# A change to a kernel

A Trainium2 kernel in raw Bass. Each change is traced through the code before it is run; then its result is given, and at the end why.

## The inputs

The reference program's inputs, by name, type and shape:

~~~text
x: float32 [4, 256, 128]
ctx_1024: float32 [4, 512, 128]
mask_Bx1xSxS2_ik1: int32 [4, 1, 256, 512]
L0_xattn_W_out: float32 [128, 128]
L0_xattn_b_out: float32 [128]
L0_ffn_gate_w: float32 [8, 128]
L0_ffn_gate_bias: float32 [8]
L0_ffn_w1: float32 [8, 256, 128]
L0_ffn_w2: float32 [8, 128, 256]
L0_ffn_w3: float32 [8, 256, 128]
L0_ffn_sw1: float32 [256, 128]
L0_ffn_sw2: float32 [128, 256]
L0_ffn_sw3: float32 [256, 128]
~~~

## The kernel

This version passes the check below. Parts that the changes do not touch are left out, as marked.

~~~python
from contextlib import ExitStack
import numpy as np
import concourse.bass as bass
from concourse import mybir
F32 = mybir.dt.float32
BF16 = mybir.dt.bfloat16
I32 = mybir.dt.int32
U32 = mybir.dt.uint32
F32R = mybir.dt.float32r
ALU = mybir.AluOpType
ACT = mybir.ActivationFunctionType
AX = mybir.AxisListType
P = 128
B, SQ, D, SK = 4, 256, 128, 512
HEADS, DH = 16, 8
GH = 4
GROUPS = HEADS // GH
STEPS = B * GROUPS
KT = SK // P
QT = SQ // P
TOK = B * SQ
TT = TOK // P
E, INTER, TOPK = 8, 256, 2
MT = INTER // P
HALF = 512
NHALF = TOK // HALF
HT = HALF // P
EPS = 1e-5
MASKED = -99957650920014020608.0
SCALE = 1.0 / float(np.sqrt(DH))
LOWEST = -3.0e38
MINUS_ONES = 0xBF80BF80
K_PARTS = [0, 0, 0, 1, 1, 2]
Q_PARTS = [0, 1, 2, 0, 1, 0]
SLOTS = len(K_PARTS)
SHIFT_ROW = 64
SUM_ROW = DH
C_ID, C_MEAN, C_ONE, C_LT = 0, P, 2 * P, 3 * P
C_W = 3 * P + E * E
EARLY = 4
UNITS = [(e, h) for h in range(NHALF) for e in range(EARLY)] + [(e, h) for e in range(EARLY, E + 1) for h in range(NHALF)]
LAG = 2
W_SLOTS = 5
def routed(v):
    return sum(e > 0 for e, _ in UNITS[:v])
def split_behind(v):
    e = W_SLOTS + (v - EARLY - 2) // 2
    return e if v > EARLY and (v - EARLY) % 2 == 0 and e <= E else None
def last_unit(e):
    return max(v for v, (f, _) in enumerate(UNITS) if f == e)
def build(nc, xT, ctxT, ctx, mask, wo, bo, gateT, gbias, ffn, cst, outT, comb):
    with ExitStack() as st:
        def sb(name, shape, dt=F32):
            return st.enter_context(nc.sbuf_tensor(name, shape, dt))
        def sem(name):
            return st.enter_context(nc.semaphore(name))
        def sems(name, n=2):
            return [sem(f"{name}{i}") for i in range(n)]
# ... lines 59 to 85 left out
        prob = [sb(f"prob{i}", [P, KT, GH, SQ]) for i in range(2)]
# ... lines 87 to 110 left out
        w_raw = [sb(f"w_raw{i}", [P, 3 * INTER]) for i in range(2)]
        w_p = [[sb(f"w_p{i}_{r}", [P, 3 * INTER], F32R)[:] for r in range(2)] for i in range(W_SLOTS - 2)]
        words = k_st[0][:].rearrange("p h k -> p (h k)").bitcast(F32R)
        w_p += [[words[:, 3 * INTER * (2 * i + r):3 * INTER * (2 * i + r + 1)] for r in range(2)] for i in range(2)]
        g_p = [[sb(f"g_p{i}_{r}", [P, MT, HALF], F32R) for r in range(2)] for i in range(2)]
        def reuse(i):
            return prob[0][:, i].rearrange("p j q -> p (j q)")
        sil = [reuse(0), reuse(1)]
        gat = [reuse(2), reuse(3)]
        cb = [prob[1][:, i, 0:HALF // SQ].rearrange("p j q -> p (j q)") for i in range(3)]
        ps = st.enter_context(nc.psum_tensor("ps", [P, 8, 512], F32))
        MAXB, PVB, MISC = 4, 6, 7
        H3 = [2, 4]
        def H1(v):
            return 0 if v else MAXB
        YB = 6
        cst_in, x0_in, x_in, k0_in, k_in, v_in, m0_in, m_in, wo_in, gate_in = [
            sem(n) for n in "cst_in x0_in x_in k0_in k_in v_in m0_in m_in wo_in gate_in".split()]
        k_stacked, q_stacked, shift_in = sems("k_stacked"), sems("q_stacked"), sems("shift_in")
# ... lines 130 to 138 left out
        rstd_ok, diag_ok, norm_ok = sems("rstd_ok"), sems("diag_ok"), sems("norm_ok")
        xh_ok, xl_ok = sem("xh_ok"), sem("xl_ok")
        lg_ok, r_chain, ex_in, ex_ok, cw_ok, cwT_ok = (
            sem("lg_ok"), sem("r_chain"), sem("ex_in"), sem("ex_ok"), sem("cw_ok"), sem("cwT_ok"))
        comb_out = sem("comb_out")
        cb_in = sems("cb_in", 3)
        w_in = sems("w_in")
        wh_ok, wl_ok = sem("wh_ok"), sem("wl_ok")
        h1_ok, h3_ok, sil_ok, scaled_ok = sem("h1_ok"), sem("h3_ok"), sem("sil_ok"), sem("scaled_ok")
        gat_ok, gh_ok, gl_ok, y_ok, ot_ok, out_done = (
            sem("gat_ok"), sem("gh_ok"), sem("gl_ok"), sem("y_ok"), sem("ot_ok"), sem("out_done"))
        def misc_ops(n, u, place):
            b, g = divmod(n, GROUPS)
            at = (g, u, place)
            ops = []
            if (u, place) == (1, "a") and n + 1 < STEPS:
                ops.append(("shift", n + 1))
            if b + 1 < B:
                ops += {(0, 0, "b"): [("mean1", b + 1)], (0, 2, "a"): [("var1", b + 1)],
                        (0, 3, "b"): [("bc1", b + 1)]}.get(at, [])
            if b:
                ops += {(1, 0, "a"): [("oT", b - 1)], (1, 0, "b"): [("wout", b - 1)], (1, 2, "a"): [("mean2", b - 1)],
                        (1, 3, "a"): [("var2", b - 1)], (2, 0, "b"): [("bc2", b - 1)],
                        (2, 2, "a"): [("gate", b - 1)]}.get(at, [])
            if (n, u, place) == CWT0:
                ops.append(("cwT", 0))
            return ops
        ROUTE0 = (GROUPS * 3 + 2, 0)
        CWT0 = (GROUPS * 3 + 3, 0, "b")
        VALUES_AT = {0: (0, 1), 1: (2, 3)}
        TURN_AT = 3
        SPLIT_AT = [(6, 2), (7, 0), (14, 0), (14, 2), (15, 0)]
        misc_all = [("mean1", 0), ("var1", 0), ("bc1", 0), ("shift", 0)]
        for n in range(STEPS):
            for u in range(KT):
                misc_all += misc_ops(n, u, "a") + misc_ops(n, u, "b")
        misc_all += [(w, B - 1) for w in ("oT", "wout", "mean2", "var2", "bc2", "gate")] + [("cwT", 1)]
        misc_at = {op: i for i, op in enumerate(misc_all)}
        block = st.enter_context(nc.Block())
        @block.sync
        def _(sp):
            sp.dma_start(xt[:, 0:SQ], xT[:, 0:SQ]).then_inc(x0_in, 16)
            sp.dma_start(cs[:], cst).then_inc(cst_in, 16)
            sp.dma_start(mask_i[:, 0:QT, :], mask[0:SQ].rearrange("(t p) k -> p t k", p=P)).then_inc(m0_in, 16)
            def stack(b):
                i = b % 2
                if b >= 2:
                    sp.wait_ge(scored, KT * GROUPS * (b - 1))
                else:
                    sp.wait_ge(stack_zero[i], 2)
                sp.wait_ge(kp_ok, b + 1)
                for s, part in enumerate(K_PARTS):
                    sp.dma_start(k_st[i][DH * s:DH * s + DH, :, :], k_part[:, part, :]).then_inc(k_stacked[i], 16)
                sp.wait_ge(qp_ok, b + 1)
                for s, part in enumerate(Q_PARTS):
                    sp.dma_start(q_st[i][DH * s:DH * s + DH, :, :], q_part[:, part, :]).then_inc(q_stacked[i], 16)
# ... lines 195 to 207 left out
            def load_w(e):
                sp.wait_ge(wl_ok, e - 1)
                sp.dma_start(w_raw[e % 2][:], ffn[e]).then_inc(w_in[e % 2], 16)
            def load_cb(v):
                e, h = UNITS[v]
                k = routed(v)
                if k >= 3:
                    sp.wait_ge(scaled_ok, k - 2)
                sp.dma_start(cb[k % 3], comb[e - 1:e, HALF * h:HALF * (h + 1)].broadcast_to([P, HALF])
                             ).then_inc(cb_in[k % 3], 16)
            def store_comb(h):
                sp.wait_ge(cwT_ok, h + 1)
                sp.dma_start(comb[:, HALF * h:HALF * (h + 1)].rearrange("e (t p) -> e t p", p=P), cwT[:]
                             ).then_inc(comb_out, 16)
                sp.wait_ge(comb_out, 16 * (h + 1))
# ... lines 223 to 239 left out
        def _(act):
            act.dma_start(kT[:, 0, :], ctxT[0]).then_inc(k0_in, 16)
            def square(i, b):
                act.wait_ge(dif_ok[i], b + 1)
                nc.scalar.activation(sq[i][:], dif[i][:], ACT.Square).then_inc(sq_ok[i], 1)
            square(0, 0)
            for first in (x0_in, cst_in, k0_in, m0_in):
                act.wait_ge(first, 16)
            act.dma_start(vN[:], ctx.rearrange("(t p) d -> p t d", p=P)).then_inc(v_in, 16)
            act.dma_start(kT[:, 1:, :], ctxT[1:].rearrange("b d k -> d b k")).then_inc(k_in, 16)
            act.dma_start(wo_sb[:], wo).then_inc(wo_in, 16)
            act.dma_start(bo_sb[:], bo).then_inc(wo_in, 16)
            act.dma_start(gate_sb[:], gateT).then_inc(gate_in, 16)
            act.dma_start(gb_sb[:], gbias.broadcast_to([P, E])).then_inc(gate_in, 16)
            def shift_row(n):
                b, g = divmod(n, GROUPS)
                act.wait_ge(misc_written, misc_at["shift", n] + 1)
                if n >= 2:
                    act.wait_ge(shift_in[n % 2], 16 * (n // 2))
                nc.scalar.copy(s_row[:, n % 2, :], ps[0:3 * GH, MISC, 0:SQ // 2].bitcast(BF16)).then_inc(srow_ok, 1)
                act.wait_ge(srow_ok, n + 1)
                if g == 0 and b >= 2:
                    act.wait_ge(scored, KT * GROUPS * (b - 1))
                if n == 0:
                    act.wait_ge(stack_zero[0], 2)
                if n == GROUPS:
                    act.wait_ge(stack_zero[1], 2)
                act.dma_start(q_st[b % 2][SHIFT_ROW:SHIFT_ROW + 3, GH * g:GH * g + GH, :], s_row[:, n % 2, :]
                              ).then_inc(shift_in[n % 2], 16)
            def pv_copy(n):
                act.wait_ge(pv_ok, n + 1)
                if n:
                    act.wait_ge(pvt_ok, n)
                nc.scalar.copy(pv_sb[:], ps[:, PVB, 0:SQ]).then_inc(pv_copied, 1)
            def oT_copy(b):
                act.wait_ge(misc_written, misc_at["oT", b] + 1)
                nc.scalar.copy(oT[:], ps[:, MISC, 0:SQ]).then_inc(oT_ok, 1)
            def cwT_copy(h):
                act.wait_ge(misc_written, misc_at["cwT", h] + 1)
                if h:
                    act.wait_ge(comb_out, 16 * h)
                nc.scalar.copy(cwT[:], ps[0:E * HT, MISC, 0:P]).then_inc(cwT_ok, 1)
            def route_exp(h):
                act.wait_ge(ex_in, h + 1)
                nc.scalar.activation(ex[:], ex[:], ACT.Exp).then_inc(ex_ok, 1)
            def x_high(b):
                act.wait_ge(norm_ok[1], b + 1)
                c = slice(SQ * b, SQ * (b + 1))
                nc.scalar.copy(xn2_p[0][:, c], xn2[:, c]).then_inc(xh_ok, 1)
            def w_high(e):
                act.wait_ge(w_in[e % 2], 16 * (e // 2 + 1))
                if e == 3:
                    act.wait_ge(scored, KT * GROUPS * (B - 1))
                if e >= W_SLOTS:
                    act.wait_ge(y_ok, last_unit(e - W_SLOTS) + 1)
                nc.scalar.copy(w_p[e % W_SLOTS][0], w_raw[e % 2][:]).then_inc(wh_ok, 1)
            def misc_use(what, i):
                if what == "shift":
                    shift_row(i)
                if what == "mean1":
                    square(0, i)
                if what == "mean2":
                    square(1, i)
                if what == "oT":
                    oT_copy(i)
                if what == "cwT":
                    cwT_copy(i)
            shift_row(0)
            for n in range(STEPS):
                for u in range(KT):
                    act.wait_ge(scored, KT * n + u + 1)
                    if n >= 2 and u == 0:
                        act.wait_ge(pv_ok, n - 1)
                    bank = 2 * (u % 2)
                    nc.scalar.activation(prob[n % 2][:, u].rearrange("p j q -> p (j q)"),
                                         ps[:, bank:bank + 2, :].rearrange("p a q -> p (a q)"),
                                         ACT.Exp, scale=SCALE).then_inc(exp_ok, 1)
# ... lines 317 to 326 left out
            def silu(v):
                act.wait_ge(h1_ok, v + 1)
                if v >= 2:
                    act.wait_ge(gat_ok, v - 1)
                nc.scalar.activation(sil[v % 2], ps[:, H1(v):H1(v) + MT, :].rearrange("p m t -> p (m t)"),
                                     ACT.Silu).then_inc(sil_ok, 1)
            def gate_high(v):
                act.wait_ge(gat_ok, v + 1)
                if v >= 2:
                    act.wait_ge(y_ok, v - 1)
                nc.scalar.copy(g_p[v % 2][0][:].rearrange("p m t -> p (m t)"), gat[v % 2]).then_inc(gh_ok, 1)
            pv_copy(STEPS - 1)
            silu(0)
            oT_copy(B - 1)
            silu(1)
            square(1, B - 1)
            gate_high(0)
            silu(2)
            x_high(B - 1)
            route_exp(1)
            gate_high(1)
            silu(3)
            gate_high(2)
            cwT_copy(1)
            silu(4)
            gate_high(3)
            for v in range(5, len(UNITS)):
                silu(v)
                gate_high(v - 1)
                if split_behind(v):
                    w_high(split_behind(v))
            gate_high(len(UNITS) - 1)
        @block.gpsimd
        def _(pool):
            G = nc.gpsimd
            G.memset(mhalf[:], -0.5).then_inc(v_zero, 1)
            G.memset(k_st[0][:].bitcast(U32), 0).then_inc(stack_zero[0], 1)
            pool.wait_ge(stack_zero[0], 2)
            G.memset(k_st[0][SHIFT_ROW:SHIFT_ROW + 3, :, :].bitcast(U32), MINUS_ONES).then_inc(ones_ok[0], 1)
            pool.wait_ge(ones_ok[0], 1)
            pool.wait_ge(v_zero, 1)
            def power(i, b):
                pool.wait_ge(var_ok[i], b + 1)
                G.tensor_tensor(rstd[i][:], vareps[i][:], mhalf[:], ALU.pow).then_inc(rstd_ok[i], 1)
            def split_q(b):
                pool.wait_ge(norm_ok[0], b + 1)
                pool.wait_ge(q_stacked[(b - 1) % 2], 16 * SLOTS * ((b - 1) // 2 + 1))
                G.tensor_copy(q_part[:, 0, :], qn[:]).then_inc(qp_chain, 1)
                pool.wait_ge(qp_chain, 3 * b + 1)
                G.tensor_tensor(q_rest[:], qn[:], q_part[:, 0, :], ALU.subtract).then_inc(qp_chain, 1)
                pool.wait_ge(qp_chain, 3 * b + 2)
                G.tensor_copy(q_part[:, 1, :], q_rest[:]).then_inc(qp_chain, 1)
                pool.wait_ge(qp_chain, 3 * b + 3)
                G.tensor_tensor(q_part[:, 2, :], q_rest[:], q_part[:, 1, :], ALU.subtract).then_inc(qp_ok, 1)
            def split_k(b):
                if b == 1:
                    pool.wait_ge(k_in, 16)
                pool.wait_ge(k_stacked[(b - 1) % 2], 16 * SLOTS * ((b - 1) // 2 + 1))
                G.tensor_copy(k_part[:, 0, :], kT[:, b, :]).then_inc(kp_chain, 1)
                pool.wait_ge(kp_chain, 3 * b + 1)
                G.tensor_tensor(k_rest[:], kT[:, b, :], k_part[:, 0, :], ALU.subtract).then_inc(kp_chain, 1)
                pool.wait_ge(kp_chain, 3 * b + 2)
                G.tensor_copy(k_part[:, 1, :], k_rest[:]).then_inc(kp_chain, 1)
                pool.wait_ge(kp_chain, 3 * b + 3)
                G.tensor_tensor(k_part[:, 2, :], k_rest[:], k_part[:, 1, :], ALU.subtract).then_inc(kp_ok, 1)
            def shift_parts(n):
                i = n % 2
                pool.wait_ge(max_taken, QT * GH * (n + 1))
                if n >= 2:
                    pool.wait_ge(srow_ok, n - 1)
                G.tensor_copy(s_part[:, i, :, 0, :], rmax[:, i]).then_inc(sp_chain, 1)
                pool.wait_ge(sp_chain, 3 * n + 1)
                G.tensor_tensor(s_rest[:], rmax[:, i], s_part[:, i, :, 0, :], ALU.subtract).then_inc(sp_chain, 1)
                pool.wait_ge(sp_chain, 3 * n + 2)
                G.tensor_copy(s_part[:, i, :, 1, :], s_rest[:]).then_inc(sp_chain, 1)
                pool.wait_ge(sp_chain, 3 * n + 3)
                G.tensor_tensor(s_part[:, i, :, 2, :], s_rest[:], s_part[:, i, :, 1, :],
                                ALU.subtract).then_inc(sp_ok, 1)
            def place_v(n):
                b, g = divmod(n, GROUPS)
                if n >= GROUPS:
                    pool.wait_ge(pv_ok, n - GROUPS + 1)
                G.tensor_copy(
                    v_st[:, g, :, :, 0:DH],
                    vN[:, KT * b:KT * b + KT, GH * DH * g:GH * DH * (g + 1)].rearrange("p t (j d) -> p t j d", d=DH)
                ).then_inc(v_placed, 1)
            def split_x(b):
                pool.wait_ge(norm_ok[1], b + 1)
                c = slice(SQ * b, SQ * (b + 1))
                G.tensor_copy(xn2_p[0][:, c], xn2[:, c]).then_inc(xh_ok, 1)
                pool.wait_ge(xh_ok, b + 1)
                G.tensor_tensor(xn2_p[1][:, c], xn2[:, c], xn2_p[0][:, c].bitcast(F32), ALU.subtract).then_inc(xl_ok, 1)
            def w_low(e):
                pool.wait_ge(wh_ok, e + 1)
                i = e % W_SLOTS
                G.tensor_tensor(w_p[i][1], w_raw[e % 2][:], w_p[i][0].bitcast(F32), ALU.subtract).then_inc(wl_ok, 1)
            power(0, 0)
            G.memset(v_st[:], 0.0).then_inc(v_zero, 1)
            pool.wait_ge(v_zero, 2)
            G.memset(v_st[:, :, :, :, SUM_ROW:SUM_ROW + 1], 1.0).then_inc(v_zero, 1)
            G.memset(k_st[1][:].bitcast(U32), 0).then_inc(stack_zero[1], 1)
            pool.wait_ge(stack_zero[1], 2)
            G.memset(k_st[1][SHIFT_ROW:SHIFT_ROW + 3, :, :].bitcast(U32), MINUS_ONES).then_inc(ones_ok[1], 1)
            pool.wait_ge(ones_ok[1], 1)
            pool.wait_ge(v_zero, 3)
            shift_parts(0)
            pool.wait_ge(v_in, 16)
            for n in range(GROUPS):
                place_v(n)
            split_k(1)
            shift_parts(1)
            for n in range(STEPS):
                b, g = divmod(n, GROUPS)
                for u in range(KT):
                    for what, i in misc_ops(n, u, "a"):
                        if what == "var1":
                            power(0, i)
                        if what == "var2":
                            power(1, i)
                    if u == 3 and n + 2 < STEPS:
                        shift_parts(n + 2)
                    for what, i in misc_ops(n, u, "b"):
                        if what == "bc1":
                            split_q(i)
                        if what == "bc2":
                            split_x(i)
                    if u == 2 and n and n + GROUPS - 1 < STEPS:
                        place_v(n + GROUPS - 1)
                    if g == 3 and u == 3 and b + 2 < B:
                        split_k(b + 2)
                    if (n, u) in SPLIT_AT:
                        w_low(SPLIT_AT.index((n, u)))
            def scale(v):
                k = routed(v)
                pool.wait_ge(cb_in[k % 3], 16 * (k // 3 + 1))
                pool.wait_ge(sil_ok, v + 1)
                s = sil[v % 2].rearrange("p (m t) -> p m t", m=MT)
                G.tensor_tensor(s, s, cb[k % 3].unsqueeze(1).broadcast_to([P, MT, HALF]), ALU.mult
                                ).then_inc(scaled_ok, 1)
            scale(1)
            power(1, B - 1)
            scale(2)
            scale(3)
            for v in range(EARLY + 1, len(UNITS)):
                scale(v)
                if split_behind(v):
                    w_low(split_behind(v))
        @block.vector
        def _(dve):
            V = nc.vector
            def norm_dif(i, b):
                src = (xt, x1)[i]
                dve.wait_ge(misc_written, misc_at[f"mean{i + 1}", b] + 1)
                if i == 1:
                    dve.wait_ge(x1_ok, b + 1)
                V.tensor_tensor(dif[i][:], src[:, SQ * b:SQ * (b + 1)], ps[:, MISC, 0:SQ],
                                ALU.subtract).then_inc(dif_ok[i], 1)
            def norm_var(i, b):
                dve.wait_ge(misc_written, misc_at[f"var{i + 1}", b] + 1)
                V.tensor_scalar(vareps[i][:], ps[:, MISC, 0:QT], EPS, None, ALU.add).then_inc(var_ok[i], 1)
            def norm_diag(i, b):
                dve.wait_ge(rstd_ok[i], b + 1)
                for t in range(QT):
                    ins = V.tensor_scalar(diag[i][:, t, :], ident, rstd[i][:, t:t + 1], None, ALU.mult)
                ins.then_inc(diag_ok[i], 1)
            def norm_out(i, b):
                dve.wait_ge(misc_written, misc_at[f"bc{i + 1}", b] + 1)
                if i == 0 and b:
                    dve.wait_ge(qp_ok, b)
                out = (qn[:], xn2[:, SQ * b:SQ * (b + 1)])[i]
                V.tensor_tensor(out, dif[i][:], ps[:, MISC, 0:SQ], ALU.mult).then_inc(norm_ok[i], 1)
            def masks(b):
                dve.wait_ge((m0_in, m_in)[b % 2], 16 * (b // 2 + 1))
                i = b % 2
                V.tensor_scalar(mask_b[:, QT * b:QT * (b + 1), :], mask_i[:, QT * i:QT * (i + 1), :], 0.0, MASKED,
                                ALU.is_equal, ALU.mult).then_inc(mask_ok, 1)
            def row_max(n, j, tiles=range(QT)):
                b = n // GROUPS
                if n >= 2 and j == 0 and tiles[0] == 0:
                    dve.wait_ge(sp_ok, n - 1)
                for t in tiles:
                    dve.wait_ge(max_scored, QT * (GH * n + j) + t + 1)
                    V.tensor_tensor_reduce(out=junk[:, t, :], in0=ps[:, MAXB + t, :], in1=mask_b[:, QT * b + t, :],
                                           scale=1.0, scalar=LOWEST, op0=ALU.add, op1=ALU.max,
                                           accum_out=rmax[:, n % 2, t, j:j + 1]).then_inc(max_taken, 1)
            def normalize(n):
                b, g = divmod(n, GROUPS)
                dve.wait_ge(pvt_ok, n + 1)
                o = ps[:, PVB, SQ:2 * SQ].rearrange("p (t j d) -> p t j d", t=QT, j=GH)
                V.reciprocal(rsum[:], o[:, :, :, SUM_ROW]).then_inc(rsum_ok, 1)
                dve.wait_ge(rsum_ok, n + 1)
                if g == 0 and b:
                    dve.wait_ge(misc_written, misc_at["oT", b - 1] + 1)
                V.tensor_tensor(o_nat[:, :, GH * g:GH * (g + 1), :], o[:, :, :, 0:DH],
                                rsum[:].unsqueeze(3).broadcast_to([P, QT, GH, DH]), ALU.mult).then_inc(on_ok, 1)
            def residual(b):
                dve.wait_ge(misc_written, misc_at["wout", b] + 1)
                if b == 0:
                    dve.wait_ge(wo_in, 32)
                V.scalar_tensor_tensor(out=x1[:, SQ * b:SQ * (b + 1)], in0=ps[:, MISC, 0:SQ], scalar=bo_sb[:, 0:1],
                                       in1=xt[:, SQ * b:SQ * (b + 1)], op0=ALU.add, op1=ALU.add).then_inc(x1_ok, 1)
            def gate_copy(b):
                dve.wait_ge(misc_written, misc_at["gate", b] + 1)
                V.tensor_copy(lg[:, QT * b:QT * (b + 1), :],
                              ps[:, MISC, 0:QT * E].rearrange("p (t e) -> p t e", e=E)).then_inc(lg_ok, 1)
            def misc_use(what, i):
                if what in ("mean1", "mean2"):
                    norm_dif(int(what[-1]) - 1, i)
                if what in ("var1", "var2"):
                    norm_var(int(what[-1]) - 1, i)
                if what in ("bc1", "bc2"):
                    norm_out(int(what[-1]) - 1, i)
                if what == "wout":
                    residual(i)
                if what == "gate":
                    gate_copy(i)
            def split(part, rest, src, chain, done):
                V.tensor_copy(part[:, 0, :], src).then_inc(chain, 1)
                dve.wait_ge(chain, 1)
                V.tensor_tensor(rest[:], src, part[:, 0, :], ALU.subtract).then_inc(chain, 1)
                dve.wait_ge(chain, 2)
                V.tensor_copy(part[:, 1, :], rest[:]).then_inc(chain, 1)
                dve.wait_ge(chain, 3)
                V.tensor_tensor(part[:, 2, :], rest[:], part[:, 1, :], ALU.subtract).then_inc(done, 1)
            steps = [0]
            def link(ins):
                steps[0] += 1
                ins.then_inc(r_chain, 1)
                dve.wait_ge(r_chain, steps[0])
            def route_scores(h):
                dve.wait_ge(lg_ok, 2 * (h + 1))
                l = lg[:, HT * h:HT * (h + 1), :]
                link(V.tensor_reduce(r1[:], l, AX.X, ALU.max))
                V.tensor_tensor(ex[:], l, r1[:].unsqueeze(2).broadcast_to([P, HT, E]), ALU.subtract).then_inc(ex_in, 1)
            def route_weights(h):
                dve.wait_ge(ex_ok, h + 1)
                if h == 0:
                    dve.wait_ge(gate_in, 32)
                link(V.tensor_reduce(r1[:], ex[:], AX.X, ALU.add))
                link(V.reciprocal(r1[:], r1[:]))
                link(V.tensor_tensor(scr[:], ex[:], r1[:].unsqueeze(2).broadcast_to([P, HT, E]), ALU.mult))
                link(V.tensor_tensor(bia[:], scr[:], gb_sb[:].unsqueeze(1).broadcast_to([P, HT, E]), ALU.add))
                other = bia[:].unsqueeze(2).broadcast_to([P, HT, E, E])
                own = bia[:].unsqueeze(3).broadcast_to([P, HT, E, E])
                V.tensor_tensor(gtm[:], other, own, ALU.is_gt).then_inc(r_chain, 1)
                steps[0] += 1
                link(V.tensor_tensor(eqm[:], other, own, ALU.is_equal))
                link(V.tensor_tensor(eqm[:], eqm[:], lower.rearrange("p (a b) -> p a b", a=E).unsqueeze(1)
                                     .broadcast_to([P, HT, E, E]), ALU.mult))
                link(V.tensor_tensor(gtm[:], gtm[:], eqm[:], ALU.add))
                link(V.tensor_reduce(rank[:], gtm[:], AX.X, ALU.add))
                if h:
                    dve.wait_ge(misc_written, misc_at["cwT", h - 1] + 1)
                V.scalar_tensor_tensor(out=cw[:].rearrange("p e t -> p t e"), in0=rank[:], scalar=float(TOPK),
                                       in1=scr[:], op0=ALU.is_lt, op1=ALU.mult).then_inc(cw_ok, 1)
            for i in range(2):
                V.memset(q_st[i][:].bitcast(U32), 0).then_inc(stack_zero[i], 1)
# ... lines 584 to 587 left out
            dve.wait_ge(kp_chain, 1)
            V.tensor_tensor(k_rest[:], kT[:, 0, :], k_part[:, 0, :], ALU.subtract).then_inc(kp_chain, 1)
            norm_var(0, 0)
            dve.wait_ge(kp_chain, 2)
            V.tensor_copy(k_part[:, 1, :], k_rest[:]).then_inc(kp_chain, 1)
            dve.wait_ge(kp_chain, 3)
            V.tensor_tensor(k_part[:, 2, :], k_rest[:], k_part[:, 1, :], ALU.subtract).then_inc(kp_ok, 1)
            norm_diag(0, 0)
            V.tensor_copy(identb[:, 0, :], ident).then_inc(identb_ok, 1)
            V.tensor_copy(identb[:, 1, :], ident).then_inc(identb_ok, 1)
            norm_out(0, 0)
            dve.wait_ge(norm_ok[0], 1)
            split(q_part, q_rest, qn[:], qp_chain, qp_ok)
            masks(0)
            dve.wait_ge(mask_ok, 1)
            for n in range(2):
                for j in range(GH):
                    row_max(n, j)
            for n in range(STEPS):
                b, g = divmod(n, GROUPS)
                for u in range(KT):
                    if n + 2 < STEPS:
                        if u == 0 and (n + 2) % GROUPS == 0:
                            dve.wait_ge(mask_ok, (n + 2) // GROUPS + 1)
                        row_max(n + 2, u, [0])
                    for op in misc_ops(n, u, "a"):
                        misc_use(*op)
                    if n + 2 < STEPS:
                        row_max(n + 2, u, [1])
                    if u == TURN_AT and n:
                        normalize(n - 1)
                    for op in misc_ops(n, u, "b"):
                        misc_use(*op)
                        if op[0] == "mean1":
                            masks(b + 1)
                    if (g, u) == (0, 2) and b + 1 < B:
                        norm_diag(0, b + 1)
                    if (g, u) == (1, 3) and b:
                        norm_diag(1, b - 1)
                    if (n, u) == ROUTE0:
                        route_scores(0)
                    if (n, u) == (ROUTE0[0], ROUTE0[1] + 1):
                        route_weights(0)
            normalize(STEPS - 1)
            def gate_unit(v):
                dve.wait_ge(h3_ok, v + 1)
                if UNITS[v][0]:
                    dve.wait_ge(scaled_ok, routed(v + 1))
                else:
                    dve.wait_ge(sil_ok, v + 1)
                if v >= 2:
                    dve.wait_ge(gl_ok, v - 1)
                bank = H3[v % 2]
                V.tensor_tensor(gat[v % 2], sil[v % 2], ps[:, bank:bank + MT, :].rearrange("p m t -> p (m t)"),
                                ALU.mult).then_inc(gat_ok, 1)
            def gate_low(v):
                dve.wait_ge(gh_ok, v + 1)
                V.tensor_tensor(g_p[v % 2][1][:].rearrange("p m t -> p (m t)"), gat[v % 2],
                                g_p[v % 2][0][:].bitcast(F32).rearrange("p m t -> p (m t)"),
                                ALU.subtract).then_inc(gl_ok, 1)
            residual(B - 1)
            norm_dif(1, B - 1)
            gate_unit(0)
            norm_var(1, B - 1)
            norm_diag(1, B - 1)
            norm_out(1, B - 1)
            gate_low(0)
            c = slice(SQ * (B - 1), SQ * B)
            dve.wait_ge(xh_ok, B)
            V.tensor_tensor(xn2_p[1][:, c], xn2[:, c], xn2_p[0][:, c].bitcast(F32), ALU.subtract).then_inc(xl_ok, 1)
            gate_copy(B - 1)
            route_scores(1)
            gate_unit(1)
            gate_low(1)
            route_weights(1)
            gate_unit(2)
            gate_low(2)
            gate_unit(3)
            gate_low(3)
            for v in range(4, len(UNITS)):
                gate_unit(v)
                gate_low(v)
            for h in range(NHALF):
                dve.wait_ge(y_ok, len(UNITS) - NHALF + h + 1)
                V.tensor_tensor(x1[:, h * HALF:(h + 1) * HALF], ps[:, YB + h, :], x1[:, h * HALF:(h + 1) * HALF],
                                ALU.add).then_inc(ot_ok, 1)
        @block.tensor
        def _(pe):
            T = nc.tensor
            READ = {"mean1": dif_ok[0], "mean2": dif_ok[1], "var1": var_ok[0], "var2": var_ok[1], "bc1": norm_ok[0],
                    "bc2": norm_ok[1], "shift": srow_ok, "wout": x1_ok, "gate": lg_ok, "oT": oT_ok, "cwT": cwT_ok}
            def misc_free(k):
                if k:
                    what, i = misc_all[k - 1]
                    pe.wait_ge(READ[what], i + 1)
            def misc_op(what, i):
                misc_free(misc_at[what, i])
                out = ps[:, MISC, :]
                if what in ("mean1", "mean2"):
                    src = xt if what == "mean1" else x1
                    if what == "mean1":
                        pe.wait_ge(*((x_in, 16) if i else (x0_in, 16)))
                    else:
                        pe.wait_ge(x1_ok, i + 1)
                    ins = T.matmul(out[:, 0:SQ], mean_w, src[:, SQ * i:SQ * (i + 1)], start=True, stop=True)
                if what in ("var1", "var2"):
                    z = int(what[-1]) - 1
                    pe.wait_ge(sq_ok[z], i + 1)
                    for t in range(QT):
                        ins = T.matmul(out[:, t:t + 1], sq[z][:, P * t:P * (t + 1)], mean_w[:, 0:1], start=True, stop=True)
                if what in ("bc1", "bc2"):
                    z = int(what[-1]) - 1
                    pe.wait_ge(diag_ok[z], i + 1)
                    ins = T.matmul(out[:, 0:SQ], ones, diag[z][:].rearrange("p t q -> p (t q)"), start=True, stop=True)
                if what == "shift":
                    pe.wait_ge(sp_ok, i + 1)
                    for t in range(QT):
                        ins = T.transpose(out[0:3 * GH, P // 2 * t:P // 2 * (t + 1)].bitcast(BF16),
                                          s_part[:, i % 2, t].rearrange("p r j -> p (r j)"), identb[:, 0, :])
                if what == "oT":
                    pe.wait_ge(on_ok, GROUPS * (i + 1))
                    for t in range(QT):
                        ins = T.transpose(out[:, P * t:P * (t + 1)], o_nat[:, t].rearrange("p h d -> p (h d)"), ident)
                if what == "wout":
                    if i == 0:
                        pe.wait_ge(wo_in, 32)
                    pe.wait_ge(oT_ok, i + 1)
                    ins = T.matmul(out[:, 0:SQ], wo_sb[:], oT[:], start=True, stop=True)
                if what == "gate":
                    if i == 0:
                        pe.wait_ge(gate_in, 32)
                    pe.wait_ge(norm_ok[1], i + 1)
                    for t in range(QT):
                        ins = T.matmul(out[:, E * t:E * (t + 1)], xn2[:, SQ * i + P * t:SQ * i + P * (t + 1)], gate_sb[:],
                                       start=True, stop=True)
                if what == "cwT":
                    pe.wait_ge(cw_ok, i + 1)
                    ins = T.transpose(out[0:E * HT, 0:P], cw[:].rearrange("p e t -> p (e t)"), ident)
                ins.then_inc(misc_written, 1)
            def max_scores(n, j, tiles=range(QT)):
                b, g = divmod(n, GROUPS)
                if g == 0 and j == 0 and tiles[0] == 0:
                    pe.wait_ge(ones_ok[b % 2], 1)
                    pe.wait_ge(k_stacked[b % 2], 16 * SLOTS * (b // 2 + 1))
                    pe.wait_ge(q_stacked[b % 2], 16 * SLOTS * (b // 2 + 1))
                h = GH * g + j
                for t in tiles:
                    r = QT * (GH * n + j) + t
                    if r >= QT:
                        pe.wait_ge(max_taken, r - QT + 1)
                    T.matmul(ps[:, MAXB + t, :], q_st[b % 2][:, h, P * t:P * (t + 1)], k_st[b % 2][:, h, :],
                             start=True, stop=True).then_inc(max_scored, 1)
            def scores(n, u):
# ... lines 741 to 743 left out
                if KT * n + u >= 2:
                    pe.wait_ge(exp_ok, KT * n + u - 1)
                for a in range(2):
                    out = ps[:, 2 * (u % 2) + a, :]
# ... lines 748 to 751 left out
                    for t in range(QT):
                        ins = T.matmul(out.rearrange("p (c q) -> p c q", c=2)[:, :, P * t:P * (t + 1)],
                                       mask_b[:, QT * b + t, P * u:P * (u + 1)], identb[:],
                                       start=False, stop=(t == QT - 1), skip_group_check=True)
                ins.then_inc(scored, 1)
            def values(n, tiles):
                pe.wait_ge(exp_ok, KT * n + tiles[-1] + 1)
                if tiles[0] == 0:
                    pe.wait_ge(v_placed, n + 1)
# ... lines 761 to 767 left out
                if tiles[-1] == KT - 1:
                    ins.then_inc(pv_ok, 1)
            def transpose_out(n):
                pe.wait_ge(pv_copied, n + 1)
                for t in range(QT):
                    ins = T.transpose(ps[:, PVB, SQ + P * t:SQ + P * (t + 1)], pv_sb[:, P * t:P * (t + 1)], ident)
                ins.then_inc(pvt_ok, 1)
            def three(bank, lhs, rhs, start=True, stop=True):
                for k, (a, b) in enumerate([(0, 0), (0, 1), (1, 0)]):
                    ins = T.matmul(ps[:, bank, :], lhs[a], rhs[b], start=start and k == 0, stop=stop and k == 2,
                                   skip_group_check=True)
                return ins
            def w_part(v, first):
                w = w_p[UNITS[v][0] % W_SLOTS]
                return [w[r][:, first:first + P] for r in range(2)]
            def h1(v, tiles=range(MT)):
                e, h = UNITS[v]
                pe.wait_ge(wl_ok, e + 1)
                pe.wait_ge(xl_ok, 2 * (h + 1))
                if v == 1:
                    pe.wait_ge(exp_ok, KT * STEPS - 1)
                if v > 1:
                    pe.wait_ge(sil_ok, v)
                x = [xn2_p[r][:, HALF * h:HALF * (h + 1)] for r in range(2)]
                for m in tiles:
                    ins = three(H1(v) + m, w_part(v, P * m), x)
                if tiles[-1] == MT - 1:
                    ins.then_inc(h1_ok, 1)
            pe.wait_ge(cst_in, 16)
            misc_op("mean1", 0)
            misc_op("var1", 0)
            misc_op("bc1", 0)
            pe.wait_ge(identb_ok, 2)
            for j in range(GH):
                max_scores(0, j)
            for j in range(GH):
                if j == 2:
                    misc_op("shift", 0)
                max_scores(1, j)
            pe.wait_ge(mask_ok, 1)
            for n in range(STEPS):
                for u in range(KT):
                    if (n, u) == (STEPS - 1, 0):
                        pe.wait_ge(max_taken, QT * GH * STEPS)
                        h1(0)
                    if n + 2 < STEPS:
                        max_scores(n + 2, u, [0])
                    scores(n, u)
# ... lines 816 to 823 left out
                    for op in misc_ops(n, u, "b"):
                        misc_op(*op)
            def h3(v, tiles=range(MT)):
                h = UNITS[v][1]
                if v >= 2:
                    pe.wait_ge(gat_ok, v - 1)
                elif v == 1:
                    pe.wait_ge(sil_ok, 1)
                else:
                    pe.wait_ge(exp_ok, KT * STEPS)
                x = [xn2_p[r][:, HALF * h:HALF * (h + 1)] for r in range(2)]
                for m in tiles:
                    ins = three(H3[v % 2] + m, w_part(v, INTER + P * m), x)
                if tiles[-1] == MT - 1:
                    ins.then_inc(h3_ok, 1)
            def down(v):
                e, h = UNITS[v]
                pe.wait_ge(gl_ok, v + 1)
                for m in range(MT):
                    ins = three(YB + h, w_part(v, 2 * INTER + P * m), [g_p[v % 2][r][:, m, :] for r in range(2)],
                                start=(e == 0 and m == 0), stop=(e == E and m == MT - 1))
                ins.then_inc(y_ok, 1)
            last = B - 1
            values(STEPS - 1, range(KT - 1))
            values(STEPS - 1, [KT - 1])
            h1(1, [0])
            transpose_out(STEPS - 1)
            h1(1, [1])
            misc_op("oT", last)
# ... lines 853 to 859 left out
            misc_op("bc2", last)
            h3(2)
            misc_op("gate", last)
            pe.wait_ge(on_ok, STEPS)
            down(0)
            h1(3)
            down(1)
            h3(3)
            h1(4)
            down(2)
            misc_op("cwT", 1)
            misc_free(len(misc_all))
            h3(4)
            down(3)
            for v in range(5, len(UNITS) + LAG):
                if v < len(UNITS):
                    h1(v)
                    h3(v)
                if v > 5:
                    down(v - LAG)
def kernel(**inputs):
    import concourse.bacc as _bacc
    from concourse.bass_utils import run_bass_kernel_spmd as _run
    a = {k: np.asarray(v) for k, v in inputs.items()}
    order = np.arange(D).reshape(HEADS, DH).T.reshape(-1)
    def up(w, sw):
        return np.concatenate([sw[None], w]).transpose(0, 2, 1)[:, order]
    def down(w, sw):
        w = np.concatenate([sw[None], w])[:, order].transpose(0, 2, 1)
        return w.reshape(E + 1, MT, P, D).transpose(0, 2, 1, 3).reshape(E + 1, P, MT * D)
    ffn = np.concatenate([up(a["L0_ffn_w1"], a["L0_ffn_sw1"]), up(a["L0_ffn_w3"], a["L0_ffn_sw3"]),
                          down(a["L0_ffn_w2"], a["L0_ffn_sw2"])], axis=2)
    cst = np.zeros((P, C_W), np.float32)
    cst[:, C_ID:C_ID + P] = np.eye(P)
    cst[:, C_MEAN:C_MEAN + P] = 1.0 / D
    cst[:, C_ONE:C_ONE + P] = 1.0
    cst[:, C_LT:] = np.tril(np.ones((E, E)), -1).reshape(-1)
    arrays = {
        "xT": a["x"].reshape(TOK, D).T[order], "ctxT": a["ctx_1024"].transpose(0, 2, 1)[:, order],
        "ctx": a["ctx_1024"].reshape(B * SK, D), "mask": a["mask_Bx1xSxS2_ik1"].reshape(TOK, SK),
        "wo": a["L0_xattn_W_out"].T[:, order], "bo": a["L0_xattn_b_out"][order].reshape(D, 1),
        "gateT": a["L0_ffn_gate_w"].T[order], "gbias": a["L0_ffn_gate_bias"].reshape(1, E), "ffn": ffn, "cst": cst,
    }
    arrays = {f"in_{k}": np.ascontiguousarray(v) for k, v in arrays.items()}
    nc = _bacc.Bacc("TRN2", target_bir_lowering=False, num_devices=1)
    args = [nc.dram_tensor(k, v.shape, mybir.dt.from_np(v.dtype), kind="ExternalInput").ap() for k, v in arrays.items()]
    out = nc.dram_tensor("out_0_dram", (P, TOK), F32, kind="ExternalOutput").ap()
    comb = nc.dram_tensor("comb_dram", (E, TOK), F32, kind="Internal").ap()
    build(nc, *args, out, comb)
    r = _run(nc, [arrays], core_ids=[0])
    got = np.asarray(r.results[0]["out_0_dram"])
    y = np.empty((TOK, D), np.float32)
    y[:, order] = got.T
    return y.reshape(B, SQ, D)
~~~

## The check

Each version is built for the chip and then run in the instruction-level simulator with its race detector on. The run must end, and the outputs must be finite and agree with the reference within bounds. A version can fail by a data race, a semaphore race, a deadlock, NaN or inf, wrong values, a read of memory that it has not written, or a refusal by the build. The simulator fills memory that was never written with NaN and refuses most reads of bytes that still belong to an earlier tile.

## Change 1, to the kernel above

~~~diff
--- before.py
+++ after.py
@@ -153,9 +153,9 @@
             ops = []
             if (u, place) == (1, "a") and n + 1 < STEPS:
                 ops.append(("shift", n + 1))
-            if b + 1 < B:
-                ops += {(0, 0, "b"): [("mean1", b + 1)], (0, 2, "a"): [("var1", b + 1)],
-                        (0, 3, "b"): [("bc1", b + 1)]}.get(at, [])
+            if b + 2 < B:
+                ops += {(3, 0, "b"): [("mean1", b + 2)], (3, 2, "a"): [("var1", b + 2)],
+                        (3, 3, "b"): [("bc1", b + 2)]}.get(at, [])
             if b:
                 ops += {(1, 0, "a"): [("oT", b - 1)], (1, 0, "b"): [("wout", b - 1)], (1, 2, "a"): [("mean2", b - 1)],
                         (1, 3, "a"): [("var2", b - 1)], (2, 0, "b"): [("bc2", b - 1)],
@@ -168,7 +168,7 @@
         VALUES_AT = {0: (0, 1), 1: (2, 3)}
         TURN_AT = 3
         SPLIT_AT = [(6, 2), (7, 0), (14, 0), (14, 2), (15, 0)]
-        misc_all = [("mean1", 0), ("var1", 0), ("bc1", 0), ("shift", 0)]
+        misc_all = [("mean1", 0), ("var1", 0), ("bc1", 0), ("mean1", 1), ("shift", 0), ("var1", 1), ("bc1", 1)]
         for n in range(STEPS):
             for u in range(KT):
                 misc_all += misc_ops(n, u, "a") + misc_ops(n, u, "b")
@@ -304,6 +304,7 @@
                     oT_copy(i)
                 if what == "cwT":
                     cwT_copy(i)
+            square(0, 1)
             shift_row(0)
             for n in range(STEPS):
                 for u in range(KT):
@@ -341,10 +342,10 @@
             silu(1)
             square(1, B - 1)
             gate_high(0)
+            gate_high(1)
             silu(2)
             x_high(B - 1)
             route_exp(1)
-            gate_high(1)
             silu(3)
             gate_high(2)
             cwT_copy(1)
@@ -430,11 +431,14 @@
             pool.wait_ge(ones_ok[1], 1)
             pool.wait_ge(v_zero, 3)
             shift_parts(0)
-            pool.wait_ge(v_in, 16)
-            for n in range(GROUPS):
-                place_v(n)
+            power(0, 1)
             split_k(1)
             shift_parts(1)
+            pool.wait_ge(v_in, 16)
+            place_v(0)
+            split_q(1)
+            for n in range(1, GROUPS):
+                place_v(n)
             for n in range(STEPS):
                 b, g = divmod(n, GROUPS)
                 for u in range(KT):
@@ -452,7 +456,7 @@
                             split_x(i)
                     if u == 2 and n and n + GROUPS - 1 < STEPS:
                         place_v(n + GROUPS - 1)
-                    if g == 3 and u == 3 and b + 2 < B:
+                    if (g, u) == (2, 1) and b + 2 < B:
                         split_k(b + 2)
                     if (n, u) in SPLIT_AT:
                         w_low(SPLIT_AT.index((n, u)))
@@ -465,6 +469,9 @@
                                 ).then_inc(scaled_ok, 1)
             scale(1)
             power(1, B - 1)
+            pool.wait_ge(gh_ok, 1)
+            G.tensor_tensor(g_p[0][1][:].rearrange("p m t -> p (m t)"), gat[0],
+                            g_p[0][0][:].bitcast(F32).rearrange("p m t -> p (m t)"), ALU.subtract).then_inc(gl_ok, 1)
             scale(2)
             scale(3)
             for v in range(EARLY + 1, len(UNITS)):
@@ -600,9 +607,16 @@
             split(q_part, q_rest, qn[:], qp_chain, qp_ok)
             masks(0)
             dve.wait_ge(mask_ok, 1)
-            for n in range(2):
-                for j in range(GH):
-                    row_max(n, j)
+            for j in range(GH):
+                row_max(0, j)
+            misc_use("mean1", 1)
+            row_max(1, 0)
+            row_max(1, 1)
+            misc_use("var1", 1)
+            row_max(1, 2)
+            norm_diag(0, 1)
+            row_max(1, 3)
+            misc_use("bc1", 1)
             for n in range(STEPS):
                 b, g = divmod(n, GROUPS)
                 for u in range(KT):
@@ -618,10 +632,10 @@
                         normalize(n - 1)
                     for op in misc_ops(n, u, "b"):
                         misc_use(*op)
-                        if op[0] == "mean1":
-                            masks(b + 1)
-                    if (g, u) == (0, 2) and b + 1 < B:
-                        norm_diag(0, b + 1)
+                    if (g, u) == (0, 0) and b + 1 < B:
+                        masks(b + 1)
+                    if (g, u) == (3, 2) and b + 2 < B:
+                        norm_diag(0, b + 2)
                     if (g, u) == (1, 3) and b:
                         norm_diag(1, b - 1)
                     if (n, u) == ROUTE0:
@@ -649,18 +663,17 @@
             norm_dif(1, B - 1)
             gate_unit(0)
             norm_var(1, B - 1)
+            gate_unit(1)
             norm_diag(1, B - 1)
             norm_out(1, B - 1)
-            gate_low(0)
+            gate_low(1)
             c = slice(SQ * (B - 1), SQ * B)
             dve.wait_ge(xh_ok, B)
             V.tensor_tensor(xn2_p[1][:, c], xn2[:, c], xn2_p[0][:, c].bitcast(F32), ALU.subtract).then_inc(xl_ok, 1)
             gate_copy(B - 1)
             route_scores(1)
-            gate_unit(1)
-            gate_low(1)
+            gate_unit(2)
             route_weights(1)
-            gate_unit(2)
             gate_low(2)
             gate_unit(3)
             gate_low(3)
@@ -800,10 +813,14 @@
             pe.wait_ge(identb_ok, 2)
             for j in range(GH):
                 max_scores(0, j)
-            for j in range(GH):
-                if j == 2:
-                    misc_op("shift", 0)
-                max_scores(1, j)
+            misc_op("mean1", 1)
+            max_scores(1, 0)
+            max_scores(1, 1)
+            misc_op("shift", 0)
+            max_scores(1, 2)
+            misc_op("var1", 1)
+            max_scores(1, 3)
+            misc_op("bc1", 1)
             pe.wait_ge(mask_ok, 1)
             for n in range(STEPS):
                 for u in range(KT):
@@ -866,10 +883,10 @@
             down(1)
             h3(3)
             h1(4)
+            h3(4)
             down(2)
             misc_op("cwT", 1)
             misc_free(len(misc_all))
-            h3(4)
             down(3)
             for v in range(5, len(UNITS) + LAG):
                 if v < len(UNITS):
~~~

### Trace

1. The diff, hunk by hunk.
   - `misc_ops`: mean1/var1/bc1 move from group 0 for batch b+1 to group 3 for b+2 (MISC bank 7, `misc_written`).
   - `misc_all`: mean1, var1 and bc1 of batch 1 go around shift 0.
   - ACT start: `square(0, 1)` before `shift_row(0)`.
   - ACT tail: `gate_high(1)` moves ahead of `silu(2)`.
   - Pool start: `power(0, 1)`, `split_q(1)` early, v placement later.
   - Pool loop: `split_k(b + 2)` from (3,3) to (2,1).
   - Pool tail: a new subtract writes `g_p[0][1]` from `gat[0]` and `g_p[0][0]`, waits `gh_ok` 1 and increments `gl_ok`.
   - DVE start: norm work of batch 1 among the `row_max(1, j)` calls.
   - DVE loop: `masks(b + 1)` at (0,0), `norm_diag(0, b + 2)` at (3,2).
   - DVE tail: `gate_unit(1)` before `norm_diag(1, 3)`, `gate_low(0)` removed, `gate_low(1)` in its place, `gate_unit(2)` before `route_weights(1)`.
   - PE start: batch 1 misc ops among the max scores. PE tail: `h3(4)` before `down(2)`.

2. Does the PE order match `misc_all`? PE issues mean1 0, var1 0, bc1 0, mean1 1, shift 0, var1 1, bc1 1, which are indices 0 to 6. `misc_free` waits `norm_ok[0]` 1, `dif_ok[0]` 2, `srow_ok` 1 and `var_ok[0]` 2 in turn. Shift 1 then waits `norm_ok[0]` 2. Bank 7 is freed before each write.

3. Can the prologue lock up? DVE runs `row_max(0, 0..3)`, so `max_taken` is 8, then `norm_dif(0, 1)` waits `misc_written` 4. PE reaches mean1 1 after `max_scores(0, 3)`, with nothing later needed. ACT `square(0, 1)` waits `dif_ok[0]` 2 and then goes to `shift_row(0)`. Pool `shift_parts(0)` waits `max_taken` 8 and gives `sp_ok` 1 for shift 0. PE `max_scores(1, 2)` has r = 12, 13 and waits `max_taken` 11 and 12; `row_max(1, 0)` and `(1, 1)` supply 12. PE then issues var1 1, `misc_written` 6, and DVE `norm_var(0, 1)` passes. `max_scores(1, 3)` waits 13 and 14, supplied by `row_max(1, 2)`. `norm_diag(0, 1)` waits `rstd_ok[0]` 2, and `power(0, 1)` stands before `shift_parts(1)` in Pool, so Pool is not held by `max_taken` 16 first. No cycle appears.

4. Is `x_in` loaded in time? That DMA is in left-out lines. `stack(1)` waits `qp_ok` 2, which always needed mean1 1 and thus `x_in`, so the load must precede `stack(1)` on its queue or the passing version would hang.

5. Are the prologue buffers safe? `sq[0]` is rewritten after `dif_ok[0]` 2, behind `misc_written` 4, behind the variance matmuls of batch 0. `rstd[0]` is rewritten after `var_ok[0]` 2, issued after `norm_diag(0, 0)` on the strict FIFO DVE. `qn` is rewritten under `dve.wait_ge(qp_ok, b)` with b = 1. `split_q(1)` waits `q_stacked[0]` 96, six DMAs of 16, before touching `q_part`; this also orders Pool's `qp_chain` increments after DVE's three.

6. The loop. At n = 3, mean1 2, var1 2 and bc1 2 run at u = 0, 2, 3. `power(0, 2)` runs at (3,2)a, before DVE's `norm_diag(0, 2)`, and bc1 comes at (3,3)b. `norm_out(0, 2)` waits `qp_ok` 2. `split_q(2)` waits `q_stacked[1]` 96. `split_k(2)` at n = 2, u = 1 waits `k_stacked[1]` 96 from `stack(1)`. At n = 6 `split_k(3)` waits `k_stacked[0]` 192 from `stack(2)`, which needs `scored` 16 (end of n = 3) and `kp_ok` 3. At n = 6 `max_scores(8, 0)` waits `q_stacked[0]` 192, whose source `split_q(2)` ended at n = 3. For n = 7, batch 3 repeats this, and b = 2 and 3 emit none. `masks(b + 1)` keeps its old place (0,0)b.

7. Can the tail lock up? ACT `gate_high(1)` waits `gat_ok` 2. `gate_unit(1)` waits `h3_ok` 2 and `scaled_ok` routed(2) = 1. `scale(1)` is first in the Pool tail and waits `sil_ok` 2, from `silu(1)`, earlier on ACT. The call of `h3(1)` is in the left-out lines of the PE tail; since the printed remainder starts at `misc_op("bc2", last)` and then `h3(2)`, it lies before bc2. Thus moving `gate_unit(1)` ahead of `norm_diag(1, 3)` makes no cycle through bc2. `silu(2)` follows. `h3(2)` waits `gat_ok` 1, and `down(0)` lets `gate_high(2)` pass its `y_ok` 1. `h3(4)` waits `gat_ok` 3, given by `gate_unit(2)`, which needs `scaled_ok` 2 and `h3_ok` 3; neither needs `down(2)` or cwT 1.

8. Is the new Pool subtract legal? Both inputs and the output are in SBUF, and its F32R output with a bitcast F32 input has the form of `w_low`. `g_p[0][0]` is written by `gate_high(0)` before `gh_ok` 1, and `gat[0]` by `gate_unit(0)` before that.

9. Who now increments `gl_ok`? Unit 0 does so from Pool; unit 1 and later from DVE (`gate_low(v)`). In the old code all increments came from DVE in unit order, so a count of v + 1 meant units 0 to v. Does anything order Pool's increment before DVE's first? DVE's waits up to `gate_low(1)` are `scaled_ok` 1 and `rstd_ok[1]` 4, both from Pool instructions ahead of the subtract, then bc2's `misc_written`, then `gh_ok` 2. `gh_ok` 2 comes from ACT's second `gate_high`, which waits only `gat_ok` 2. None needs the Pool subtract to be complete. In the other direction Pool waits only `gh_ok` 1, so it does not follow `gate_low(1)` either. The two increments are unordered.

10. Does a wait depend on which comes first? PE `down(0)` has `pe.wait_ge(gl_ok, v + 1)`, that is `gl_ok` 1. Either increment can meet it. If DVE's does, PE reads `g_p[0][1]` with Pool possibly still writing it. PE's earlier waits (`norm_ok[1]` 4 for gate, `gat_ok` 1 for `h3(2)`, `on_ok` 16) say nothing about the subtract. No `scaled_ok` wait lies on PE before `down(0)`: `h1(3)` follows it, and PE waits `sil_ok`, `gat_ok` and misc semaphores only. So nothing else closes this gap.

11. `gate_unit(2)` on DVE also waits `gl_ok` 1. It overwrites `gat[0]`, which Pool reads. Here `scaled_ok` 2 helps: `scale(2)` follows the subtract in Pool. The Trainium skill's GPSIMD page says each core starts instruction N+1 as it finishes its share of N, and completion needs all eight cores, so `scaled_ok` 2 implies the subtract's reads ended. This access is covered. `gl_ok` 2 for `down(1)` and `gate_unit(3)` needs both increments, since `gate_low(2)` comes behind `scaled_ok` 2, so those waits are sound.

12. Weighing. Build legality, prologue, loop and the tail's progress hold. The fault is `gl_ok` with two unordered incrementers under `wait_ge(gl_ok, 1)`. In time Pool may well finish first, with right values, but a race detector works on order. The semaphore ambiguity holds on every schedule, at the increments and the wait; the data race on `g_p[0][1]` is its consequence. The forecast is a semaphore race, with a data race at `down(0)` as the next likeliest report.

Verdict before the run: it fails with a semaphore race (chance of passing: 6 in 100).

### Result

The version failed with a semaphore race.

~~~text
SemaphoreRace: PE (I-3059) waits for semaphore $177 gl_ok >= 1, which can be met by Pool (I-905) (incremented it to 1) and also by DVE (I-1456) (incremented it to 2): on hardware the wait may pass after either.
~~~

## Trying a fix

Steps 9 and 10 found it: PE's `gl_ok` >= 1 (I-3059) is `down(0)`'s wait; Pool's I-905 is the new subtract, DVE's I-1456 `gate_low(1)`, each able to meet it. Ordering DVE's increment behind Pool's keeps the subtract on Pool and restores unit order.

~~~diff
--- before.py
+++ after.py
@@ -667,4 +667,5 @@
             norm_diag(1, B - 1)
             norm_out(1, B - 1)
+            dve.wait_ge(gl_ok, 1)
             gate_low(1)
             c = slice(SQ * (B - 1), SQ * B)
~~~

Before `gate_low(1)` only Pool can supply count 1, so DVE's increment follows the counted one and `down(0)` and `gate_unit(2)` both imply a finished subtract. The new wait closes no printed cycle: the subtract needs `scale(1)`, `power(1, B - 1)` and `gh_ok` 1, whose DVE inputs `gate_unit(0)` and `norm_var(1, B - 1)` come earlier. What remains is a fault in moved code that meets left-out lines, such as `h3(1)`'s place; that looks unlikely. Chance of passing: 90 in 100.

The patched version passed the check.

The run confirms that the failure is gone with Pool's subtract and every moved line kept; no hunk was tested alone, and the patched version was not run on a chip. The patch cures the fault. It gives up an overlap: DVE's `gate_low(1)` and the DVE work between it and `gate_unit(2)` now wait for the subtract, which `gate_unit(2)` already followed through `scaled_ok` 2. A semaphore of its own for unit 0, used in `down(0)` and `gate_unit(2)`, with every later count of `gl_ok` lowered by one, would need no such wait.

## Why change 1 failed

The deciding rule, stated in the message, is that a wait must not be one that either of two unordered increments can meet. An increment that a wait did not count is safe when it is ordered after the wait or after the increments that the wait counted; here DVE's had neither order. In the kernel before the change, DVE alone incremented `gl_ok`, in unit order.

A chip could be harmed: if DVE's increment lands first, `down(0)` may read `g_p[0][1]` while Pool still writes it, and no other PE wait before that read follows the subtract. Not run.

The trace in hindsight. The forecast was right, and steps 9 and 10 decided it.

Step 10 is false in "PE waits `sil_ok`, `gat_ok` and misc semaphores only": before `down(0)` PE also waits, among others, `wl_ok`, `xl_ok`, `exp_ok` and `on_ok`, none of which follows the subtract. Step 9's "DVE's waits up to `gate_low(1)` are" leaves out, among others, `h3_ok` 1 and 2, `sil_ok` 1 and `x1_ok` 4; none needs the subtract either. Its "Pool waits only `gh_ok` 1" leaves out the waits of `scale(1)` and `power(1, B - 1)` in front of the subtract; none of those follows `gate_low(1)`.

Steps 4 and 7 rested partly on left-out lines. The patched version keeps every hunk of the change and passed, which bears out the verdict of steps 2 to 8 that the prologue, the loop and the tail's progress hold. The data race that the trace named second, at `down(0)`, was not reported there, since `gl_ok` 1 now implies a finished subtract.

To carry over. When one unit's work moves to another engine but still increments the shared counting semaphore, check each wait on it: unless every increment that the wait did not count is ordered after the wait or after the increments that it counted, the count no longer says which unit is done.
